# A change to a kernel

A Trainium2 kernel in raw Bass. Each change is traced through the code before it is run; then its result is given, and at the end why.

## The inputs

The reference program's inputs, by name, type and shape:

~~~text
x: float32 [4, 256, 256]
ctx_512: float32 [4, 256, 64]
L0_attn_Wq: float32 [256, 256]
L0_attn_bq: float32 [256]
L0_attn_Wk: float32 [256, 256]
L0_attn_bk: float32 [256]
L0_attn_Wv: float32 [256, 256]
L0_attn_bv: float32 [256]
L0_attn_Wo: float32 [256, 256]
L0_attn_bo: float32 [256]
L0_xattn_Wq: float32 [64, 64]
L0_xattn_Wk: float32 [64, 64]
L0_xattn_gamma_raw: float32 []
L0_ffn_router_w: float32 [8, 256]
L0_ffn_gate_up_proj: float32 [8, 256, 1024]
L0_ffn_down_proj: float32 [8, 512, 256]
L0_ffn_shared_gate_w: float32 [256, 512]
L0_ffn_shared_up_w: float32 [256, 512]
L0_ffn_shared_down_w: float32 [512, 256]
L1_attn_slope_rate: float32 [16, 1, 1]
L1_attn_w_qkv: float32 [6144, 256]
L1_attn_w_gate: float32 [2048, 256]
L1_attn_w_out: float32 [256, 2048]
L1_attn_norm_w: float32 [2048]
L1_xattn_W: float32 [1, 128]
L1_xattn_b: float32 [1]
L1_ffn_Wg: float32 [2, 256]
L1_ffn_W0a: float32 [512, 256]
L1_ffn_b0a: float32 [512]
L1_ffn_W0b: float32 [256, 512]
L1_ffn_b0b: float32 [256]
L1_ffn_W1a: float32 [512, 256]
L1_ffn_b1a: float32 [512]
L1_ffn_W1b: float32 [256, 512]
L1_ffn_b1b: float32 [256]
~~~

## The kernel

This version passes the check below. Parts that the changes do not touch are left out, as marked.

~~~python
from contextlib import ExitStack
import concourse.bass as bass
from concourse import mybir
from concourse.alu_op_type import AluOpType as ALU
ACT = mybir.ActivationFunctionType
F32 = mybir.dt.float32
F32R = mybir.dt.float32r
U32 = mybir.dt.uint32
I32 = mybir.dt.int32
X = mybir.AxisListType.X
P = 128
B, S, E = 4, 256, 256
T = B * S // P
TB = S // P
K = E // P
H0, D0 = 16, 16
HB = P // D0
C = 64
TOPK = int(S * 0.3)
NEXP, FI = 8, 512
FB = FI // P
NSLOT = T + NEXP - 1
# ... lines 23 to 28 stand in the diff
class Chain:
    def __init__(self, eng, sem, base=0):
        self.eng, self.sem, self.base, self.n = eng, sem, base, 0
    def __call__(self, ins):
        ins.then_inc(self.sem, 1)
        self.n += 1
        self.eng.wait_ge(self.sem, self.base + self.n)
def wait_past(eng, sem, value):
    if not isinstance(value, int) or value > 0:
        eng.wait_ge(sem, value)
def decoder(nc, a, sorted_in, sorted_out, out, STOP=9):
    ctx = ExitStack()
    with ctx:
        base = -(-nc.sbuf_base // 64) * 64
        cursor = [base]
        def sb(name, shape, dt=F32):
            n = 4
            for s in shape[1:]:
                n *= s
            at = cursor[0]
            cursor[0] = at + -(-n // 64) * 64
            assert cursor[0] <= nc.sbuf_usable_end, (name, cursor[0] - nc.sbuf_usable_end)
            return nc.alloc_sbuf_tensor_at(name, shape, dt, offset=at)
# ... lines 52 to 56 left out
        at_xn = cursor[0]
        xn = sb("xn", [P, T, E])
        at_xh = cursor[0]
        xh = sb("xh", [P, K, B * S], F32R)
        at_xl = cursor[0]
        xl = sb("xl", [P, K, B * S], F32R)
        ident = sb("ident", [P, P])
        before = sb("before", [P, P])
        ones = sb("ones", [P, P])
        headmask = sb("headmask", [P, HB])
# ... lines 67 to 74 left out
        top8 = sb("top8", [P, T, 8])
        nmax = sb("nmax", [P, PR, 2])
        psums = sb("psums", [P, 2, TB, H0])
        prec = sb("prec", [P, TB, H0])
        small_end = cursor[0] + 4096
        cursor[0] = small_end
        at_g = cursor[0]
        gu = sb("gu", [P, NEXP, K, 2 * FI])
        at_gu_tail = cursor[0] - 3 * K * 2 * FI * 4
        at_r = cursor[0]
        at_s = cursor[0]
        sgh, sgl, suh, sul = (sb(n, [P, K, FI], F32R) for n in ("sgh", "sgl", "suh", "sul"))
        at_c = cursor[0]
        qT = sb("qT", [P, K, B * S])
        kT = sb("kT", [P, K, B * S])
        v = sb("v", [P, T, E])
        awh = sb("awh", [P, 4, K, E], F32R)
        awl = sb("awl", [P, 4, K, E], F32R)
        alibi = sb("alibi", [P, H0, S])
        at_raw = cursor[0]
        aw = sb("aw", [P, 4, K, E])
        cursor[0] = at_raw
        on = sb("on", [P, TB, E])
# ... lines 98 to 104 stand in the diff
        tanh_sim = sb("tanh_sim", [P, TB, S])
        mask = sb("mask", [P, TB, S])
        span = mask[:, 0, :]
        adj_sum = sb("adj_sum", [P, TB, S])
# ... lines 109 to 118 stand in the diff
        head_raw = sb("head_raw", [P, 2, K, 3 * D1])
        v_raw = sb("v_raw", [P, K, 2 * D1])
        dn = sb("dn", [P, NEXP, FB, E])
        sd = sb("sd", [P, FB, E])
        hT = sb("hT", [P, FB, HALF])
        gate = sb("gate", [P, 2, HALF])
        xg = sb("xg", [P, 3, E])
        xgT = sb("xgT", [P, 2, K, P])
        rgate = sb("rgate", [P, 2, FI])
        rh = sb("rh", [P, 2, FI])
        rhT = sb("rhT", [P, 2, FB, P])
        yb = sb("yb", [P, 2, E])
        at_yg = cursor[0]
        yg = sb("yg", [P, T, E])
        rw = sb("rw", [P, K, NEXP])
        rwh = sb("rwh", [P, K, NEXP], F32R)
        rwl = sb("rwl", [P, K, NEXP], F32R)
        lg = sb("lg", [P, T, NEXP])
        hit = sb("hit", [P, T, NEXP])
        toplg = sb("toplg", [P, T])
        score = sb("score", [P, T])
        which = sb("which", [P, T])
        onehot = sb("onehot", [P, NEXP, T])
        upto = sb("upto", [P, NEXP, T])
        place = sb("place", [P, NEXP, T])
        ntiles = sb("ntiles", [P, NEXP])
        ends = sb("ends", [P, NEXP])
        starts = sb("starts", [P, NEXP])
        slotf = sb("slotf", [P, T])
        slot = sb("slot", [P, T], U32)
        cmp = sb("cmp", [P, NEXP, T])
        cmp2 = sb("cmp2", [1, NSLOT + 1, NEXP])
        tilef = sb("tilef", [1, NSLOT + 1])
        tile_expert = sb("tile_expert", [1, NSLOT + 1], I32)
        end_c = cursor[0]
        cursor[0] = at_yg
        lgT = sb("lgT", [NEXP, B * S])
        cursor[0] = at_s
# ... lines 157 to 160 left out
        cursor[0] = at_g
        heads = sb("heads", [P, H1, B * S])
        cursor[0] = at_c + K * 8 * D1 * 4
        decay = sb("decay", [P, H1, S + P])
        masked = sb("masked", [P, 2, TB, S + P])
        at_q = cursor[0]
# ... lines 167 to 172 left out
        cursor[0] = at_xn
        squares = sb("squares", [P, 2, HALF])
        square_sum = sb("square_sum", [P, 2, HALF])
        cursor[0] = at_q
# ... lines 177 to 184 left out
        assert cursor[0] <= at_q + 8 * B * S * 4
        cursor[0] = at_c + K * 8 * D1 * 4
        fb = sb("fb", [P, 2, FB, E])
        pair = sb("pair", [P, T, S])
        ctx2 = sb("ctx2", [C, B * S])
        ex = sb("ex", [C, 2])
        wj = sb("wj", [C, P])
        eb = sb("eb", [P, 1])
        si = sb("si", [P, T])
        assert cursor[0] <= at_q
        cursor[0] = at_g
        f0 = sb("f0", [P, 2, FB, S])
        f1 = sb("f1", [P, 2, FB, S])
        y0 = sb("y0", [P, TB, E])
        y1 = sb("y1", [P, TB, E])
        choice = sb("choice", [P, TB, 2])
        lg2 = sb("lg2", [P, TB, 2])
        cursor[0] = small_end - 2048
        rev = sb("rev", [P, NEXP])
        steps128 = sb("steps128", [P, T])
        notfirst = sb("notfirst", [P, NEXP, T])
        tile_no = sb("tile_no", [1, NSLOT + 1])
        slopes = sb("slopes", [P, H1])
        nw = sb("nw", [P, H1])
        ms = sb("ms", [P, T])
        rms = sb("rms", [P, T])
        rhalf = sb("rhalf", [P, T])
        x_in = [sem(f"x_in{b}") for b in range(B)]
        aw_in = [sem(f"aw_in{w}") for w in range(4)]
        ctx_in, small_in, shared_in = sem("ctx_in"), sem("small_in"), sem("shared_in")
        gu_in = sem("gu_in")
        consts, const_step = sem("consts"), sem("const_step")
        gam_step = sem("gam_step")
        span_ready, awh_ready, shared_hi = sem("span_ready"), sem("awh_ready"), sem("shared_hi")
        alibi_ready, aw_split, shared_split, bo_added = sem("alibi_ready"), sem("aw_split"), sem("shared_split"), sem("bo_added")
        ln_step = sem("ln_step")
        var_ready, rstd_ready, xn_ready = sem("var_ready"), sem("rstd_ready"), sem("xn_ready")
        xT_ready, xh_ready, xl_ready = sem("xT_ready"), sem("xh_ready"), sem("xl_ready")
        ctx_qk, ctx_qk_out, sim_ready, sim_out = sem("ctx_qk"), sem("ctx_qk_out"), sem("sim_ready"), sem("sim_out")
        q_ready, k_ready, v_ready = sem("q_ready"), sem("k_ready"), sem("v_ready")
        q_out, k_out, v_out = sem("q_out"), sem("k_out"), sem("v_out")
        qm_ready, s_ready, max_ready, p_ready = sem("qm_ready"), sem("s_ready"), sem("max_ready"), sem("p_ready")
        pT_ready, pT_out, pv_ready = sem("pT_ready"), sem("pT_out"), sem("pv_ready")
        o_out, oT_ready, oh_ready, ol_ready, wo_ready = (sem(n) for n in ("o_out", "oT_ready", "oh_ready", "ol_ready", "wo_ready"))
        epi_step, topk_step, tanh_ready, adj_ready, adjT_ready, adj_summed, mask_step = (
            sem(n) for n in ("epi_step", "topk_step", "tanh_ready", "adj_ready", "adjT_ready", "adj_summed", "mask_step"))
        ln3_step = sem("ln3_step")
        rw_in, sd_in, dn_in, zeroed = sem("rw_in"), sem("sd_in"), sem("dn_in"), sem("zeroed")
        lgT_out = sem("lgT_out")
        rw_split, logits_ready, route_step, top_ready, score_ready = (sem(n) for n in ("rw_split", "logits_ready", "route_step", "top_ready", "score_ready"))
# ... lines 235 to 246 left out
        v_in = sem("v_in")
        w_split, distance_ready, slopes_negated, powers_ready, decay_ready = (
            sem(n) for n in ("w_split", "distance_ready", "slopes_negated", "powers_ready", "decay_ready"))
        qd_ready, kd_ready, vd_ready, gd_ready = sem("qd_ready"), sem("kd_ready"), sem("vd_ready"), sem("gd_ready")
        qd_out, kd_out, vd_out, gd_out = sem("qd_out"), sem("kd_out"), sem("vd_out"), sem("gd_out")
        scores_ready, masked_ready, head_ready, head_out, squared, square_added = (
            sem(n) for n in ("scores_ready", "masked_ready", "head_ready", "head_out", "squared", "square_added"))
        wo_scaled, ms_ready, rms_step, rms_ready, y1_ready, y1_added = (
            sem(n) for n in ("wo_scaled", "ms_ready", "rms_step", "rms_ready", "y1_ready", "y1_added"))
        ex_ready, pair_ready, si_out, pair_out, fa_split, fg_split = (
            sem(n) for n in ("ex_ready", "pair_ready", "si_out", "pair_out", "fa_split", "fg_split"))
        fa_in = [sem(f"fa_in{i}") for i in range(2)]
        fg_in, facol_in = sem("fg_in"), sem("facol_in")
        ln45_step = sem("ln45_step")
        up_ready, f0_out, f1_out, f_ready, f_step, choice_step, x_final = (
# ... lines 262 to 269 stand in the diff
        SHARED_AT = (69, 73, 75, 77)
        SLOPES = [2.0 ** (-0.5 * (i + 1)) for i in range(H0)]
        def batch_at(n, offset):
            b, rest = divmod(n - offset, H0)
            return b - 1 if rest == 0 and 1 <= b <= B else None
        block = ctx.enter_context(nc.Block())
        def flat(ap):
            return ap.rearrange("p a b -> p (a b)")
        @block.sync
        def _(sp):
            xv = a["x"].rearrange("b (t p) e -> b p t e", p=P)
            sp.dma_start(ctxT[:], a["ctxT"]).then_inc(ctx_in, 16)
            sp.dma_start(xw[:], a["xw"]).then_inc(ctx_in, 16)
            for b in range(B):
                sp.dma_start(x[:, TB * b:TB * b + TB, :], xv[b]).then_inc(x_in[b], 16)
            for w in range(4):
                sp.dma_start(aw[:, w, :, :], a["aw"][w].rearrange("(k p) n -> p k n", p=P)).then_inc(aw_in[w], 16)
            sp.dma_start(bcol[:], a["abcol"]).then_inc(small_in, 16)
            sp.dma_start(brow[:], a["abrow"].rearrange("(o r) n -> o r n", o=1).broadcast_to([P, 2, E])).then_inc(small_in, 16)
# ... lines 289 to 297 stand in the diff
            sp.wait_ge(consts, 1)
            for j in range(NSLOT):
# ... lines 300 to 306 stand in the diff
                sp.dma_start(dn[:, e], a["dn"][e].rearrange("(f p) n -> p f n", p=P)).then_inc(dn_in, 16)
            def load_tile(j):
                wait_past(sp, xg_turned, j - 2)
                sp.dma_start(xg[:, j % 3, :], sorted_in[j * P:(j + 1) * P, :]).then_inc(xg_in[j % 3], 16)
            sp.wait_ge(scattered, 16 * T)
            for j in range(3):
                load_tile(j)
            for j in range(NSLOT):
                if j + 3 < NSLOT:
                    load_tile(j + 3)
                sp.wait_ge(y_out, j + 1)
                sp.dma_start(sorted_out[j * P:(j + 1) * P, :], yb[:, j % 2, :]).then_inc(y_stored[j % 2], 16)
            if STOP <= 3:
                sp.wait_ge(done, 1)
                sp.dma_start(out.rearrange("b (t p) e -> p (b t) e", p=P), x[:]).then_inc(out_done, 16)
                sp.wait_ge(out_done, 16)
                return
            sp.dma_start(slopes[:], a["slopes"].broadcast_to([P, H1])).then_inc(slopes_in, 16)
            sp.dma_start(nw[:], a["nw"]).then_inc(nw_in, 16)
            def load_head(h, i):
                if not isinstance(h, int) or h >= 2:
                    sp.wait_ge(w_split, h - 1)
                sp.dma_start(head_raw[:, i], a["heads"][ds(h, 1)].rearrange("o p k n -> p (o k) n")).then_inc(head_in[i], 16)
            def load_v(h):
# ... lines 331 to 333 left out
                sp.dma_start(v_raw[:], a["vpairs"][ds(pair_no, 1)].rearrange("o p k n -> p (o k) n")).then_inc(v_in, 16)
# ... lines 335 to 346 left out
            sp.dma_start(eb[:], a["eb"].broadcast_to([P, 1])).then_inc(late_in, 16)
# ... lines 348 to 356 left out
            sp.dma_start(fbrow[:], a["fbrow"].rearrange("(o r) n -> o r n", o=1).broadcast_to([P, 2, E])).then_inc(facol_in, 16)
# ... lines 358 to 368 left out
        def _(pool):
            step = Chain(pool, const_step)
            step(pool.memset(ones[:], 1.0))
            pool.memset(mhalf[:], -0.5)
            pool.memset(zero_row[:], 0.0)
            pool.affine_select(ident[:], ones[:], [[-1, P]], ALU.is_equal, 0.0, base=0, channel_multiplier=1)
            step(pool.memset(headmask[:], -1.0 / D0 ** 0.5))
            step(pool.affine_select(headmask[:], headmask[:], [[-D0, HB]], ALU.is_ge, 0.0, base=0, channel_multiplier=1))
            pool.affine_select(headmask[:], headmask[:], [[D0, HB]], ALU.is_ge, 0.0, base=D0 - 1, channel_multiplier=-1)
            pool.iota(rev[:], [[-1, NEXP]], base=NEXP, channel_multiplier=0, allow_small_or_imprecise_dtypes=True)
            pool.iota(steps128[:], [[P, T]], base=0, channel_multiplier=0, allow_small_or_imprecise_dtypes=True)
            pool.iota(tile_no[:], [[1, NSLOT + 1]], base=0, channel_multiplier=0, allow_small_or_imprecise_dtypes=True)
            step(pool.memset(notfirst[:], 1.0))
            pool.memset(notfirst[:, :, 0:1], 0.0)
            pool.affine_select(before[:], ones[:], [[1, P]], ALU.is_gt, 0.0, base=0, channel_multiplier=-1)\
                .then_inc(consts, 1)
            step(pool.iota(span[:], [[-1, S]], base=P, channel_multiplier=1, allow_small_or_imprecise_dtypes=True))
            pool.affine_select(span[:], span[:], [[-1, S]], ALU.is_ge, BIG, base=P, channel_multiplier=1)\
                .then_inc(span_ready, 1)
            def root(n, slot):
                pool.wait_ge(var_ready, n + 1)
                pool.tensor_tensor(rstd[:, slot], ve[:, slot], mhalf[:], ALU.pow).then_inc(rstd_ready, 1)
            root(0, 0)
            root(1, 1)
            root(2, 0)
            root(3, 1)
            for w in range(4):
                pool.wait_ge(awh_ready, w + 1)
                pool.tensor_tensor(awl[:, w], aw[:, w], awh[:, w].bitcast(F32), ALU.subtract).then_inc(aw_split, 1)
            def split_shared(i):
                w, part, k = i // (2 * K), i // K % 2, i % K
                hi, lo = ((sgh, sgl), (suh, sul))[w]
                if part == 0:
                    pool.tensor_tensor(hi[:, k], shared_raw[:, w, k], ones[:, 0:1].broadcast_to([P, FI]), ALU.mult)\
                        .then_inc(shared_hi, 1)
                else:
                    pool.wait_ge(shared_hi, w * K + K)
                    pool.tensor_tensor(lo[:, k], shared_raw[:, w, k], hi[:, k].bitcast(F32), ALU.subtract)\
                        .then_inc(shared_split, 1)
            def roots_of(b, n):
                pool.wait_ge(var_ready, b * 2 + B + 1 + n)
                pool.tensor_tensor(rstd[:, 0], ve[:, 0], mhalf[:], ALU.pow).then_inc(rstd_ready, 1)
            for n in range(STEPS + TAIL):
                b, h = divmod(n, H0)
# ... lines 413 to 427 stand in the diff
                        split_shared(h // 2)
                for offset in (15, 17):
                    if batch_at(n, offset) is not None:
                        roots_of(batch_at(n, offset), offset // 17)
            pool.wait_ge(rw_in, 16)
            step(pool.tensor_copy(rwh[:], rw[:]))
            pool.tensor_tensor(rwl[:], rw[:], rwh[:].bitcast(F32), ALU.subtract).then_inc(rw_split, 1)
            pool.wait_ge(zeroed, 16 * NSLOT)
            pool.wait_ge(slot_ready, 1)
            for t in range(T):
                pool.wait_ge(xs_ready, t + 1)
                pool.indirect_dma_start(out=sorted_in, out_offset=bass.IndirectOffsetOnAxis(ap=slot[:, t:t + 1], axis=0),
                                        in_=xn[:, t, :], in_offset=None).then_inc(scattered, 16)
            for i in range(2):
                pool.wait_ge(y_stored[i], 16 * ((NSLOT + 1 - i) // 2))
            for t in range(T):
                pool.indirect_dma_start(out=yg[:, t, :], out_offset=None, in_=sorted_out,
                                        in_offset=bass.IndirectOffsetOnAxis(ap=slot[:, t:t + 1], axis=0))\
                    .then_inc(yg_in[t // TB], 16)
            if STOP <= 3:
                return
            pool.wait_ge(y_ready, NSLOT)
            pool.iota(distance[:, 0:S], [[1, S]], base=0, channel_multiplier=-1, allow_small_or_imprecise_dtypes=True)
            step(pool.iota(distance[:, S:S + P], [[1, P]], base=0, channel_multiplier=-1, allow_small_or_imprecise_dtypes=True))
            pool.tensor_scalar(distance[:], distance[:], 0.0, None, ALU.max).then_inc(distance_ready, 1)
            for b in range(B):
                root(3 * B + b, b % 2)
            def split_head(h, i):
# ... lines 456 to 462 left out
                pool.tensor_tensor(wh[:, i].rearrange("p k n -> p (k n)"), head_raw[:, i].rearrange("p k n -> p (k n)"),
                                   ones[:, 0:1].broadcast_to([P, K * 3 * D1]), ALU.mult).then_inc(whi_ready, 1)
                pool.wait_ge(whi_ready, h + 1)
                pool.tensor_tensor(wl[:, i], head_raw[:, i], wh[:, i].bitcast(F32), ALU.subtract).then_inc(w_split, 1)
            def split_v(h):
# ... lines 468 to 470 left out
                pool.tensor_tensor(vh[:].rearrange("p k n -> p (k n)"), v_raw[:].rearrange("p k n -> p (k n)"),
                                   ones[:, 0:1].broadcast_to([P, K * 2 * D1]), ALU.mult).then_inc(vhi_ready, 2)
                pool.wait_ge(vhi_ready, h + 2)
                pool.tensor_tensor(vl[:], v_raw[:], vh[:].bitcast(F32), ALU.subtract).then_inc(v_split, 2)
            def add_squares(h):
                for half in range(2):
                    pool.wait_ge(squared, 2 * h + half + 1)
                    pool.tensor_tensor(square_sum[:, half], square_sum[:, half], squares[:, half], ALU.add)\
# ... lines 479 to 483 left out
            pool.affine_select(decay[:, :, 0:S], decay[:, :, 0:S], [[0, H1], [1, S]], ALU.is_ge, 0.0, base=0, channel_multiplier=-1)
            pool.affine_select(decay[:, :, S:S + P], decay[:, :, S:S + P], [[0, H1], [1, P]], ALU.is_ge, 0.0, base=0,
                               channel_multiplier=-1).then_inc(decay_ready, 1)
            pool.wait_ge(xl_ready, 3 * B)
            step(pool.memset(square_sum[:], 0.0))
            pool.wait_ge(wo_in, 16)
            pool.wait_ge(nw_in, 16)
            step(pool.tensor_scalar(nw[:], nw[:], 0.5, None, ALU.mult))
            pool.tensor_tensor(wo[:], wo[:], nw[:].unsqueeze(2).broadcast_to([P, H1, E]), ALU.mult).then_inc(wo_scaled, 1)
# ... lines 493 to 509 left out
            for i in range(2):
                pool.wait_ge(fa_in[i], 16)
                step(pool.tensor_copy(fah[:, i], fa[:, i]))
                pool.tensor_tensor(fal[:, i], fa[:, i], fah[:, i].bitcast(F32), ALU.subtract).then_inc(fa_split, 1)
            if STOP == 4:
                return
            for b in range(B):
                root(4 * B + 2 * b, b % 2)
                root(4 * B + 2 * b + 1, b % 2)
                if b == 0 and STOP > 5:
                    pool.wait_ge(fg_in, 16)
                    step(pool.tensor_copy(fgh[:], fg[:]))
                    pool.tensor_tensor(fgl[:], fg[:], fgh[:].bitcast(F32), ALU.subtract).then_inc(fg_split, 1)
        @block.vector
        def _(dve):
            ln = Chain(dve, ln_step)
            def norm_stats(link, src, slot, n_sem=var_ready):
                for t in range(TB):
                    last = dve.bn_stats(stats[:, slot, t, :], src[t])
                link(last)
                for t in range(TB):
                    last = dve.bn_aggr(mv[:, slot, t, :], stats[:, slot, t, :])
                link(last)
                dve.tensor_scalar(ve[:, slot, :], mv[:, slot, :, 1], EPS, None, ALU.add).then_inc(var_ready, 1)
            def normalise(dst, src, slot):
                for t in range(TB):
                    last = dve.tensor_scalar(dst[t], src[t], mv[:, slot, t, 0:1], rstd[:, slot, t:t + 1],
                                             ALU.subtract, ALU.mult)
                return last
            def tiles(buf, b):
                return [buf[:, TB * b + t, :] for t in range(TB)]
            def low_part(n, b):
# ... lines 542 to 563 stand in the diff
                    norm_stats(ln, tiles(x, b), b % 2)
                if b >= 1:
                    dve.wait_ge(rstd_ready, b)
                    normalise(tiles(xn, b - 1), tiles(x, b - 1), (b - 1) % 2).then_inc(xn_ready, TB)
            dve.wait_ge(small_in, 48)
            low_part(0, 0)
# ... lines 570 to 576 stand in the diff
            gs = Chain(dve, gam_step, 1)
            dve.wait_ge(gam_step, 1)
            gs(dve.tensor_scalar(gam[:, 1:2], gam[:, 1:2], 1.0, None, ALU.add))
            gs(dve.reciprocal(gam[:, 2:3], gam[:, 1:2]))
            dve.tensor_scalar(gam[:, 1:2], gam[:, 2:3], -1.0, 1.0, ALU.mult, ALU.add)
            gs(dve.tensor_scalar(gam[:, 3:4], gam[:, 2:3], 0.25, None, ALU.mult))
            def sparse_adjacency(b):
                at = (TOPK - 1) % 8
                dve.wait_ge(topk_step, (b + 1) * TOPK_LINKS)
                for t in range(TB):
                    last = dve.tensor_scalar(mask[:, t, :], sim[:, ds(b * TB + t, 1), :], top8[:, b * TB + t, at:at + 1], None,
                                             ALU.is_ge)
                last.then_inc(mask_step, 1)
                dve.wait_ge(mask_step, b + 1)
                dve.wait_ge(tanh_ready, b + 1)
                dve.scalar_tensor_tensor(flat(adj[:]), flat(tanh_sim[:]), 1.0, flat(mask[:]), ALU.add, ALU.mult)\
                    .then_inc(adj_ready, 1)
            def epilogue(b, part, link):
                xb = x[:, ds(b * TB, TB), :]
                if part == 0:
                    dve.wait_ge(p_ready, b * H0 + H0)
                    link(dve.reciprocal(prec[:], psums[:, b % 2]))
                    dve.wait_ge(pv_ready, b * H0 + H0)
                    dve.tensor_tensor(on[:].rearrange("p t (h d) -> p (t h) d", h=H0),
                                      ps[4 + b % 2][:].rearrange("p (a d) -> p a d", d=D0),
                                      flat(prec[:]).unsqueeze(2).broadcast_to([P, TB * H0, D0]),
                                      ALU.mult).then_inc(o_out, 1)
                elif part == 1:
                    dve.wait_ge(oh_ready, b + 1)
                    dve.tensor_tensor(flat(ol[:]), ps[7][:], flat(oh[:]).bitcast(F32), ALU.subtract).then_inc(ol_ready, 1)
                elif part == "adjacency":
# ... lines 608 to 614 stand in the diff
                    norm_stats(link, [x[:, ds(b * TB + t, 1), :] for t in range(TB)], 0)
                elif part == 3:
                    dve.wait_ge(rstd_ready, b * 2 + B + 1)
                    link(normalise([on[:, t, :] for t in range(TB)], [x[:, ds(b * TB + t, 1), :] for t in range(TB)], 0))
                    link(dve.scalar_tensor_tensor(xb, on[:], gam[:, 1:2], xb, ALU.mult, ALU.add))
                    link(dve.scalar_tensor_tensor(xb, adj_sum[:], gam[:, 3:4], xb, ALU.mult, ALU.add))
                    norm_stats(link, [x[:, ds(b * TB + t, 1), :] for t in range(TB)], 0)
                else:
                    dve.wait_ge(rstd_ready, b * 2 + B + 2)
                    normalise([xn[:, ds(b * TB + t, 1), :] for t in range(TB)],
                              [x[:, ds(b * TB + t, 1), :] for t in range(TB)], 0).then_inc(xn_ready, TB)
            def shared_hidden(i):
                dve.wait_ge(sgate_ready, i + 1)
                wait_past(dve, sdown_ready, (i // FB) * 2)
                dve.tensor_tensor(hT[:, i % FB, :], ps[2 + 2 * (i % 2)][:], gate[:, i % 2, :], ALU.mult)\
                    .then_inc(sh_ready, 1)
            def shared_added(b):
                dve.wait_ge(sdown_ready, b + 1)
                dve.tensor_tensor(x[:, TB * b:TB * b + TB, :], ps[5 + b % 2][:].rearrange("p (t e) -> p t e", t=TB),
                                  x[:, TB * b:TB * b + TB, :], ALU.add).then_inc(sdown_added, 1)
            link = Chain(dve, epi_step)
            for n in range(STEPS + TAIL):
                b, h = divmod(n, H0)
                for offset, part in ((6, 0), (9, 1), (11, "adjacency"), (13, 2), (15, 3), (17, 4)):
                    if batch_at(n, offset) is not None:
                        epilogue(batch_at(n, offset), part, link)
                if batch_at(n, 21) is not None:
                    low_part(B + batch_at(n, 21), batch_at(n, 21))
                if n in SHARED_AT:
                    shared_hidden(SHARED_AT.index(n))
                if n >= STEPS:
                    continue
                dve.wait_ge(s_ready, n + 1)
                wait_past(dve, pT_ready, n - PR + 1)
                if b == 0:
                    dve.wait_ge(alibi_ready, h + 1)
                bank = ps[SCORE_BANKS[n % 3]]
                dve.tensor_tensor_reduce(pr[:, n % PR, 0:P], bank[:, 0:P], alibi[:, h, P:2 * P], 1.0, 3.0e38,
                                         ALU.add, ALU.min, nmax[:, n % PR, 0:1])
                dve.tensor_tensor_reduce(pr[:, n % PR, P:3 * P], bank[:, P:3 * P], alibi[:, h, :], 1.0, 3.0e38,
# ... lines 655 to 661 stand in the diff
            dve.tensor_copy(lgT[:, HALF:2 * HALF], ps[7][0:NEXP, :]).then_inc(lgT_out, 1)
            link = Chain(dve, route_step)
            dve.wait_ge(logits_ready, 2)
            link(dve.tensor_copy(lg[:], ps[0][:, 0:T * NEXP].rearrange("p (t e) -> p t e", t=T)))
            dve.tensor_reduce(toplg[:], lg[:], X, ALU.max).then_inc(top_ready, 1)
            dve.wait_ge(top_ready, 1)
            link(dve.tensor_tensor(hit[:], lg[:], toplg[:].unsqueeze(2).broadcast_to([P, T, NEXP]), ALU.is_equal))
            link(dve.tensor_tensor(hit[:], hit[:], rev[:].unsqueeze(1).broadcast_to([P, T, NEXP]), ALU.mult))
            link(dve.tensor_reduce(which[:], hit[:], X, ALU.max))
            dve.tensor_tensor(onehot[:].rearrange("p e t -> p t e"), rev[:].unsqueeze(1).broadcast_to([P, T, NEXP]),
                              which[:].unsqueeze(2).broadcast_to([P, T, NEXP]), ALU.is_equal).then_inc(onehot_ready, 1)
            dve.wait_ge(counts_ready, 1)
            total = ps[0][:, 128:128 + T * NEXP]
            link(dve.tensor_tensor_scan(flat(upto[:]), flat(notfirst[:]), total, 0.0, ALU.mult, ALU.add))
            link(dve.tensor_tensor(flat(place[:]), flat(upto[:]), total, ALU.subtract))
            link(dve.tensor_tensor(flat(place[:]), ps[0][:, 64:64 + T * NEXP], flat(place[:]), ALU.add))
            link(dve.tensor_tensor(cmp[:], upto[:, :, T - 1:T].broadcast_to([P, NEXP, T]),
                                   steps128[:].unsqueeze(1).broadcast_to([P, NEXP, T]), ALU.is_gt))
            link(dve.tensor_reduce(ntiles[:], cmp[:], X, ALU.add))
            link(dve.tensor_tensor_scan(ends[:], ones[:, 0:NEXP], ntiles[:], 0.0, ALU.mult, ALU.add))
            link(dve.tensor_tensor(starts[:], ends[:], ntiles[:], ALU.subtract))
            link(dve.scalar_tensor_tensor(place[:], starts[:].unsqueeze(2).broadcast_to([P, NEXP, T]), float(P), place[:],
                                          ALU.mult, ALU.add))
            link(dve.tensor_tensor(place[:], place[:], onehot[:], ALU.mult))
            link(dve.tensor_reduce(slotf[:], place[:].rearrange("p e t -> p t e"), X, ALU.add))
            dve.tensor_copy(slot[:], slotf[:]).then_inc(slot_ready, 1)
            link(dve.tensor_tensor(cmp2[:], ends[0:1, :].unsqueeze(1).broadcast_to([1, NSLOT + 1, NEXP]),
                                   tile_no[:].unsqueeze(2).broadcast_to([1, NSLOT + 1, NEXP]), ALU.is_le))
            link(dve.tensor_reduce(tilef[:], cmp2[:], X, ALU.add))
# ... lines 691 to 722 left out
            def add_routed(b):
                dve.wait_ge(yg_in[b], 16 * TB)
                dve.wait_ge(sdown_added, b + 1)
                dve.tensor_tensor(x[:, TB * b:TB * b + TB, :], x[:, TB * b:TB * b + TB, :],
                                  yg[:, TB * b:TB * b + TB, :], ALU.add).then_inc(yg_added, 1)
# ... lines 728 to 736 left out
            def mask_scores(h, i):
                for p in range(2):
                    dve.wait_ge(scores_ready, 2 * h + p + 1)
                    wait_past(dve, head_ready, 2 * h + p - 1)
                    dve.tensor_tensor(masked[:, p], banks[:, 4:6, 0:S + P],
                                      decay[:, ds(h, 1), :].broadcast_to([P, TB, S + P]), ALU.mult).then_inc(masked_ready, 1)
            def gate_head(h, i):
                dve.wait_ge(gd_out, h + 1)
                for p in range(2):
                    dve.wait_ge(head_ready, 2 * h + p + 1)
                    dve.scalar_tensor_tensor(heads[:, ds(h, 1), p * HALF:(p + 1) * HALF], gd[:, i, p * HALF:(p + 1) * HALF],
                                             1.0, ps[6 + p][:], ALU.add, ALU.mult).then_inc(head_out, 1)
# ... lines 749 to 760 left out
            dve.tensor_scalar(ms[:], ps[2][:, 0:T], 1.0 / (H1 * D1), 1e-6, ALU.mult, ALU.add).then_inc(rms_step, 1)
# ... lines 762 to 764 left out
            dve.tensor_scalar(si[:], ps[3][:, 0:T], eb[:, 0:1], None, ALU.add).then_inc(si_out, 1)
            dve.wait_ge(rms_ready, 1)
            l45 = Chain(dve, ln45_step)
            def add_linear(b):
                dve.wait_ge(y1_ready, b + 1)
                for t in range(TB):
                    last = dve.scalar_tensor_tensor(x[:, TB * b + t, :], ps[b % 2][:, t * E:(t + 1) * E],
                                                    rms[:, TB * b + t:TB * b + t + 1], x[:, TB * b + t, :], ALU.mult, ALU.add)
# ... lines 773 to 779 left out
            def add_pair(b):
# ... lines 781 to 783 left out
                l45(dve.scalar_tensor_tensor(xb, xn[:, TB * b:TB * b + TB, :], 1.0 - 0.6, xb, ALU.mult, ALU.add))
                dve.wait_ge(pair_out, TB * b + TB)
                l45(dve.scalar_tensor_tensor(xb, pair[:, TB * b:TB * b + TB, :], 0.6, xb, ALU.mult, ALU.add))
# ... lines 787 to 795 left out
            def relu_hidden(b):
                dve.wait_ge(up_ready, 2 * b + 2)
                wait_past(dve, f_ready, 2 * b - 2)
                for m in range(FB):
                    last = dve.tensor_scalar(f1[:, b % 2, m, :], ps[4 + m // 2][:, (m % 2) * S:(m % 2 + 1) * S],
                                             facol[:, FB + m:FB + m + 1], 0.0, ALU.add, ALU.max)
                last.then_inc(f1_out, 1)
            def combine(b):
                link = Chain(dve, f_step, 3 * b)
                dve.wait_ge(f_ready, 2 * b + 2)
                brow2 = fbrow[:, 0:1, :].broadcast_to([P, TB, E]), fbrow[:, 1:2, :].broadcast_to([P, TB, E])
                link(dve.tensor_tensor(y0[:], ps[2][:].rearrange("p (t e) -> p t e", t=TB), brow2[0], ALU.add))
                link(dve.tensor_tensor(y1[:], ps[3][:].rearrange("p (t e) -> p t e", t=TB), brow2[1], ALU.add))
                for t in range(TB):
                    last = dve.scalar_tensor_tensor(x[:, TB * b + t, :], y0[:, t, :], choice[:, t, 0:1],
                                                    x[:, TB * b + t, :], ALU.mult, ALU.add)
                link(last)
                for t in range(TB):
                    last = dve.scalar_tensor_tensor(x[:, TB * b + t, :], y1[:, t, :], choice[:, t, 1:2],
                                                    x[:, TB * b + t, :], ALU.mult, ALU.add)
                last.then_inc(x_final, 1)
            def choose(b):
# ... lines 818 to 822 left out
                ch(dve.tensor_scalar(choice[:, :, 1:2], choice[:, :, 0:1], -1.0, 1.0, ALU.mult, ALU.add))
# ... lines 824 to 841 left out
        def _(act):
# ... lines 843 to 846 left out
            def distances(first, last):
                for h in range(first, last):
# ... lines 849 to 862 left out
            def project_out(b):
                for bank, s_in, dst, s_out, col in ((0, q_ready, qT, q_out, 0), (1, k_ready, kT, k_out, K)):
                    act.wait_ge(s_in, b + 1)
                    for k in range(K):
                        last = act.activation(dst[:, k, b * S:(b + 1) * S], ps[bank][:, k * S:(k + 1) * S], ACT.Identity,
# ... lines 868 to 870 left out
            for i in range(B):
                act.wait_ge(sim_ready, i + 1)
                act.activation(sim[:, TB * i:TB * i + TB, :], ps[3 + i][:].rearrange("p (t s) -> p t s", t=TB), ACT.Copy,
# ... lines 874 to 879 left out
            distances(8, H0)
# ... lines 881 to 887 left out
            for n in range(STEPS + TAIL):
                b, h = divmod(n, H0)
# ... lines 890 to 906 left out
                if n < STEPS and h == 8:
                    wait_past(act, adj_ready, b)
                    act.activation(tanh_sim[:], sim[:, ds(b * TB, TB), :], ACT.Tanh, scale=0.5).then_inc(tanh_ready, 1)
# ... lines 910 to 1014 left out
        def _(pe):
            def product3(dst, lh, ll, rh, rl, first, last):
                pe.matmul(dst, lh, rh, start=first, stop=False)
# ... lines 1018 to 1032 left out
            def project(b):
                pe.wait_ge(xl_ready, b + 1)
                cols = slice(b * S, (b + 1) * S)
                for w, bank, s_ready_, s_free in ((0, 0, q_ready, q_out), (1, 1, k_ready, k_out)):
                    pe.wait_ge(aw_split, w + 1)
                    wait_past(pe, s_free, b)
                    for m in range(K):
                        mc = slice(m * P, (m + 1) * P)
                        for k in range(K):
                            last = product3(ps[bank][:, m * S:(m + 1) * S], awh[:, w, k, mc], awl[:, w, k, mc],
# ... lines 1043 to 1054 left out
            for t in range(T):
                mm = pe.matmul(ps[3 + t // TB][:, (t % TB) * S:(t % TB + 1) * S], cQ[:, t * P:(t + 1) * P],
                               cK[:, (t // TB) * S:(t // TB + 1) * S], start=True, stop=True)
                if t % TB == TB - 1:
                    mm.then_inc(sim_ready, 1)
# ... lines 1060 to 1074 left out
                for i in range(TB):
                    for j in range(TB):
                        last = pe.transpose(ps[7][:, (i * TB + j) * P:(i * TB + j + 1) * P],
                                            adj[:, j, i * P:(i + 1) * P], ident[:])
                last.then_inc(adjT_ready, 1)
            def heads_out(b):
                pe.wait_ge(adj_summed, b + 1)
                for t in range(TB):
                    for k in range(K):
                        tc = slice(t * P, (t + 1) * P)
                        last = product3(ps[7][:, t * E:(t + 1) * E], oh[:, k, tc], ol[:, k, tc],
                                        awh[:, 3, k, :], awl[:, 3, k, :], k == 0, k == K - 1)
                last.then_inc(wo_ready, 1)
            def scores(n):
                b, h = divmod(n, H0)
# ... lines 1090 to 1097 stand in the diff
                wait_past(pe, pT_out, n - 1)
                for i in range(3):
                    last = pe.transpose(ps[2 + n % 2][:, i * P:(i + 1) * P], pr[:, n % PR, i * P:(i + 1) * P], ident[:])
                last.then_inc(pT_ready, 1)
            def values(n):
                b, h = divmod(n, H0)
                pe.wait_ge(pT_out, n + 1)
                if h == 0:
                    wait_past(pe, o_out, b - 1)
                c0, bank = h * D0, ps[4 + b % 2]
                pe.matmul(bank[:, c0:c0 + D0], prT[:, n % 2, 0:P], v[:, ds(b * TB, 1), c0:c0 + D0],
                          start=True, stop=True)
                pe.matmul(bank[:, E + c0:E + c0 + D0], prT[:, n % 2, P:2 * P], v[:, ds(b * TB, 1), c0:c0 + D0],
                          start=True, stop=False)
                pe.matmul(bank[:, E + c0:E + c0 + D0], prT[:, n % 2, 2 * P:3 * P], v[:, ds(b * TB + 1, 1), c0:c0 + D0],
# ... lines 1113 to 1117 left out
            def shared_up(i):
                half, m = divmod(i, FB)
                cols, mc = slice(half * HALF, (half + 1) * HALF), slice(m * P, (m + 1) * P)
                wait_past(pe, sh_ready, i - 1)
                for bank, hi, lo in ((1, sgh, sgl), (2, suh, sul)):
                    for k in range(K):
                        last = product3(ps[bank + 2 * (i % 2)][:], hi[:, k, mc], lo[:, k, mc], xh[:, k, cols], xl[:, k, cols],
# ... lines 1125 to 1158 left out
            pe.wait_ge(rw_split, 1)
            pe.wait_ge(xl_ready, 2 * B)
            for half in range(2):
                cols = slice(half * HALF, (half + 1) * HALF)
                for k in range(K):
                    last = product3(ps[7 * half][0:NEXP, :], rwh[:, k, :], rwl[:, k, :], xh[:, k, cols], xl[:, k, cols],
# ... lines 1165 to 1184 left out
            def gate_up(j):
# ... lines 1186 to 1190 left out
                for bank in range(2):
                    for k in range(K):
                        last = pe.matmul(ps[1 + 4 * (j % 2) + bank][:], xgT[:, j % 2, k, :], gu[:, ds(e, 1), k, bank * FI:(bank + 1) * FI],
# ... lines 1194 to 1202 left out
            def down(j, e):
                pe.wait_ge(rhT_out, j + 1)
                wait_past(pe, y_out, j)
                for m in range(FB):
                    last = pe.matmul(ps[4][:, 0:E], rhT[:, j % 2, m, :], dn[:, ds(e, 1), m, :], start=(m == 0), stop=(m == FB - 1))
# ... lines 1208 to 1210 left out
            pe.wait_ge(gu_in, 16 * NEXP)
# ... lines 1212 to 1380 left out
def kernel(**inputs):
# ... lines 1382 to 1391 left out
    arrays = {
# ... lines 1393 to 1399 left out
        "rw": g["L0_ffn_router_w"].T.reshape(K, P, NEXP).transpose(1, 0, 2),
        "gu": g["L0_ffn_gate_up_proj"],
# ... lines 1402 to 1427 left out
~~~

## The check

Each version is built for the chip and then run in the instruction-level simulator with its race detector on. The run must end, and the outputs must be finite and agree with the reference within bounds. A version can fail by a data race, a semaphore race, a deadlock, NaN or inf, wrong values, a read of memory that it has not written, or a refusal by the build. The simulator fills memory that was never written with NaN and refuses most reads of bytes that still belong to an earlier tile.

## Change 1, to the kernel above

~~~diff
--- before.py
+++ after.py
@@ -23,6 +23,7 @@
 HALF = B * S // 2
 H1, D1 = 16, 128
 PR = 6
+QM = 4
 BIG = 1e30
 EPS = 1e-5
 ds = bass.ds
@@ -98,7 +99,6 @@
         oh = sb("oh", [P, K, S], F32R)
         ol = sb("ol", [P, K, S], F32R)
         adj = sb("adj", [P, TB, S])
-        qm = sb("qm", [P, 2, S])
         pr = sb("pr", [P, PR, 3 * P])
         prT = sb("prT", [P, 2, 3 * P])
         work = sb("work", [P, TB, S])
@@ -109,10 +109,13 @@
         brow = sb("brow", [P, 2, E])
         cursor[0] = at_gu_tail
         sim = sb("sim", [P, T, S])
+        at_ctx = cursor[0]
         ctxT = sb("ctxT", [C, B * S])
         xw = sb("xw", [C, 2, C])
         cQ = sb("cQ", [C, B * S])
         cK = sb("cK", [C, B * S])
+        cursor[0] = at_ctx
+        qm = sb("qm", [P, QM, S])
         cursor[0] = at_xh
         shared_raw = sb("shared_raw", [P, 2, K, FI])
         cursor[0] = at_c
@@ -262,8 +265,9 @@
             sem(n) for n in ("up_ready", "f0_out", "f1_out", "f_ready", "f_step", "choice_step", "x_final"))
         done, out_done = sem("done"), sem("out_done")
         ROUNDS = -(-TOPK // 8)
-        TOPK_LINKS = TB * (2 * ROUNDS - 1)
-        TOPK_DONE = (10, 20, 27, 34, 40)
+        TOPK_PARTS = 2 * ROUNDS - 1
+        TOPK_LINKS = TB * TOPK_PARTS
+        TOPK_DONE = (24, 42, 55, 66, 76)
         STEPS = B * H0
         TAIL = 22
         SCORE_BANKS = (0, 1, 6)
@@ -289,9 +293,6 @@
             sp.dma_start(gam[:, 0:1], a["gamma"].broadcast_to([P, 1])).then_inc(small_in, 16)
             for e in range(NEXP - 3):
                 sp.dma_start(gu[:, e], a["gu"][e].rearrange("(k p) n -> p k n", p=P)).then_inc(gu_in, 16)
-            sp.wait_ge(sim_ready, B)
-            for e in range(NEXP - 2, NEXP):
-                sp.dma_start(gu[:, e], a["gu"][e].rearrange("(k p) n -> p k n", p=P)).then_inc(gu_in, 16)
             sp.wait_ge(v_ready, B)
             sp.dma_start(shared_raw[:, 0], a["sg"].rearrange("(k p) n -> p k n", p=P)).then_inc(shared_in, 16)
             sp.dma_start(shared_raw[:, 1], a["su"].rearrange("(k p) n -> p k n", p=P)).then_inc(shared_in, 16)
@@ -300,7 +301,8 @@
                 sp.dma_start(sorted_in[j * P:(j + 1) * P, :], zero_row[:]).then_inc(zeroed, 16)
             sp.wait_ge(wo_ready, B)
             sp.wait_ge(adj_summed, B)
-            sp.dma_start(gu[:, NEXP - 3], a["gu"][NEXP - 3].rearrange("(k p) n -> p k n", p=P)).then_inc(gu_in, 16)
+            for e in range(NEXP - 3, NEXP):
+                sp.dma_start(gu[:, e], a["gu"][e].rearrange("(k p) n -> p k n", p=P)).then_inc(gu_in, 16)
             sp.dma_start(rw[:], a["rw"]).then_inc(rw_in, 16)
             sp.dma_start(sd[:], a["sd"].rearrange("(f p) n -> p f n", p=P)).then_inc(sd_in, 16)
             for e in range(NEXP):
@@ -413,15 +415,15 @@
                 if n < STEPS:
                     if h == 0:
                         pool.wait_ge(q_out, b + 1)
-                    wait_past(pool, s_ready, n - 1)
-                    pool.tensor_tensor(qm[:, n % 2, :], qT[:, h // HB, ds(b * S, S)],
+                    wait_past(pool, s_ready, n - QM + 1)
+                    pool.tensor_tensor(qm[:, n % QM, :], qT[:, h // HB, ds(b * S, S)],
                                        headmask[:, h % HB:h % HB + 1].broadcast_to([P, S]), ALU.mult)\
                         .then_inc(qm_ready, 1)
-                    if h == 3:
+                    if h in (5, 7):
+                        t = TB * b + (h - 5) // 2
                         pool.wait_ge(small_in, 48)
                         pool.wait_ge(xn_ready, TB * (b + 1))
-                        pool.tensor_tensor(x[:, TB * b:TB * b + TB, :], x[:, TB * b:TB * b + TB, :],
-                                           brow[:, 1:2, :].broadcast_to([P, TB, E]), ALU.add).then_inc(bo_added, 1)
+                        pool.tensor_tensor(x[:, t, :], x[:, t, :], brow[:, 1, :], ALU.add).then_inc(bo_added, 1)
                     if b == 1 and h == 0:
                         pool.wait_ge(shared_in, 32)
                     if b == 1 and h % 2 == 0:
@@ -542,22 +544,21 @@
                 dve.wait_ge(xh_ready, n + 1)
                 dve.tensor_tensor(xl[:, :, b * S:(b + 1) * S], ps[7][:].rearrange("p (k s) -> p k s", k=K),
                                   xh[:, :, b * S:(b + 1) * S].bitcast(F32), ALU.subtract).then_inc(xl_ready, 1)
-            def topk_round(b, r):
-                base = b * TOPK_LINKS + 2 * TB * r
+            def topk_part(b, r):
+                base = b * TOPK_LINKS + TB * r
                 if r == 0:
                     dve.wait_ge(sim_out, b + 1)
-                wait_past(dve, topk_step, base)
                 for j in range(TB):
-                    left = sim[:, b * TB + j, :] if r == 0 else work[:, j, :]
-                    dve.max(top8[:, b * TB + j, :], left).then_inc(topk_step, 1)
-                if r < ROUNDS - 1:
-                    for j in range(TB):
-                        left = sim[:, b * TB + j, :] if r == 0 else work[:, j, :]
-                        dve.wait_ge(topk_step, base + 1 + j)
+                    left = sim[:, b * TB + j, :] if r < 2 else work[:, j, :]
+                    if r % 2 == 0:
+                        wait_past(dve, topk_step, base if j == 0 else 0)
+                        dve.max(top8[:, b * TB + j, :], left).then_inc(topk_step, 1)
+                    else:
+                        dve.wait_ge(topk_step, base - 1 + j)
                         dve.match_replace(work[:, j, :], top8[:, b * TB + j, :], left, -3.0e38).then_inc(topk_step, 1)
-            def topk_rounds(first, last):
+            def topk_parts(first, last):
                 for r in range(first, last):
-                    topk_round(*divmod(r, ROUNDS))
+                    topk_part(*divmod(r, TOPK_PARTS))
             for b in range(B + 1):
                 if b < B:
                     dve.wait_ge(x_in[b], 16)
@@ -570,7 +571,7 @@
             for b in range(B):
                 if b + 1 < B:
                     low_part(b + 1, b + 1)
-                topk_rounds(TOPK_DONE[0] * b // B, TOPK_DONE[0] * (b + 1) // B)
+                topk_parts(TOPK_DONE[0] * b // B, TOPK_DONE[0] * (b + 1) // B)
                 dve.wait_ge(v_ready, b + 1)
                 dve.tensor_tensor(v[:, TB * b:TB * b + TB, :], ps[2][:].rearrange("p (t e) -> p t e", t=TB),
                                   brow[:, 0:1, :].broadcast_to([P, TB, E]), ALU.add).then_inc(v_out, 1)
@@ -608,7 +609,7 @@
                     dve.wait_ge(adjT_ready, b + 1)
                     dve.tensor_tensor(flat(adj_sum[:]), ps[7][:], flat(adj[:]), ALU.add).then_inc(adj_summed, 1)
                 elif part == 2:
-                    dve.wait_ge(bo_added, b + 1)
+                    dve.wait_ge(bo_added, TB * (b + 1))
                     dve.wait_ge(wo_ready, b + 1)
                     ins = dve.tensor_tensor(xb, ps[7][:].rearrange("p (t e) -> p t e", t=TB), xb, ALU.add)
                     link(ins)
@@ -655,7 +656,7 @@
                                          ALU.add, ALU.min, nmax[:, n % PR, 1:2]).then_inc(max_ready, 1)
                 if h < H0 - 2:
                     first, n_rounds = TOPK_DONE[b], TOPK_DONE[b + 1] - TOPK_DONE[b]
-                    topk_rounds(first + n_rounds * h // (H0 - 2), first + n_rounds * (h + 1) // (H0 - 2))
+                    topk_parts(first + n_rounds * h // (H0 - 2), first + n_rounds * (h + 1) // (H0 - 2))
                 elif h == H0 - 2:
                     sparse_adjacency(b)
             dve.wait_ge(logits_ready, 1)
@@ -1090,8 +1091,8 @@
                 pe.wait_ge(qm_ready, n + 1)
                 wait_past(pe, max_ready, n - 2)
                 bank = ps[SCORE_BANKS[n % 3]]
-                pe.matmul(bank[:, 0:P], qm[:, n % 2, 0:P], kT[:, h // HB, ds(b * S, P)], start=True, stop=True)
-                pe.matmul(bank[:, P:3 * P], qm[:, n % 2, P:2 * P], kT[:, h // HB, ds(b * S, S)],
+                pe.matmul(bank[:, 0:P], qm[:, n % QM, 0:P], kT[:, h // HB, ds(b * S, P)], start=True, stop=True)
+                pe.matmul(bank[:, P:3 * P], qm[:, n % QM, P:2 * P], kT[:, h // HB, ds(b * S, S)],
                           start=True, stop=True).then_inc(s_ready, 1)
             def turn_probs(n):
                 pe.wait_ge(p_ready, n + 1)
~~~

### Trace

1. The diff in order.
 - `QM = 4` is new.
 - `qm` [P,2,S] leaves the chain between `adj` and `pr`; every later buffer of that chain drops 2048 bytes.
 - `qm` [P,4,S] is placed at `at_ctx`, over `ctxT`.
 - The top-k constants count parts: `TOPK_PARTS`, `TOPK_LINKS`, `TOPK_DONE`.
 - The sync queue drops the early `gu[6]`, `gu[7]` loads and issues 5, 6 and 7 after `wo_ready` and `adj_summed`.
 - Pool rotates `qm` by 4 and adds `brow` to `x` in two instructions, at h = 5 and 7.
 - DVE runs `topk_part` in place of `topk_round` and waits `bo_added` for TB*(b+1).
 - PE reads `qm[:, n % QM]`.

2. Rotation of `qm`. Pool at n waits `s_ready` for n-3, then writes slot n%4. That slot's last reader is scores(n-4), whose completion makes `s_ready` n-3. At n=3 the wait is skipped; at n=4 it is 1; at n=63 it is 60. PE waits `qm_ready` n+1 before reading the same slot. The four slots close.

3. Does `qm` at its new address meet live bytes? The tail is 3·2·1024·4 = 24576 bytes: `sim` takes 8192 (`gu[5]`), and `at_ctx` begins `gu[6]`. `qm` takes 4·256·4 = 4096, exactly the size of `ctxT`, so `cQ` and `cK` are clear. `ctxT` feeds the products behind `cQ` and `cK`; their exact lines are left out. Pool writes `qm` first after `q_out` 1, which follows `q_ready`. Per the Trainium skill's TensorE page, matmuls start and complete in program order, so earlier PE reads are covered if those products precede project(0); the omitted call order decides that. Nothing printed contradicts it.

4. The late `gu` loads. Before: 5 + 2 + 1 = 8 DMAs. After: 5 + 3 = 8, so `pe.wait_ge(gu_in, 16 * NEXP)` is still met. The loads overwrite `sim` and `qm`. The wait on `wo_ready` B needs heads_out(3), and the `adj_summed` wait comes after the last mask and tanh, which read `sim`. The last scores(63) gives its result long before heads_out(3) through p, pv and o. Closed.

5. Top-k counts. TOPK = 76, ROUNDS = 10, so 19 parts and 38 links per batch; 4·19 = 76 matches the last `TOPK_DONE`.
 - Part 0 runs two `max`: links 1, 2.
 - Part 1 has base 2: waits 1 and 2, links 3, 4.
 - Part 2 has base 4: waits 4, so both replaced `work` tiles are done.
 - Part 18 has base 36: waits 36, links 37, 38.
 - Batch 1, part 0 has base 38 and waits 38.
 - Batch 1, part 1 has base 40 and waits 39, so the last read of `work` from batch 0 is done.
 `sparse_adjacency(b)` runs at h=14 when `TOPK_DONE[b+1]` = 42, 55, 66, 76 parts are issued, against 19, 38, 57, 76 needed. No hang here. The pre-loop takes 24 parts, so it enters batch 1 and waits `sim_out` 2; ACT's printed loop produces all four in one run.

6. `bo_added`. For each b, h=5 gives t = 2b and h=7 gives t = 2b+1: two increments a batch, eight in all. DVE waits 2(b+1). Both follow `xn_ready` TB*(b+1), so the normalising reads of `x` are finished. The operands are SBUF [P,256] on Pool, which is legal. Closed.

7. The 2048-byte shift. Which aliases move? The chain from `at_c`, in bytes after the change: `qT` 0, `kT` 8192, `v` 16384, `awh` 24576, `awl` 32768, `alibi` 40960 to 57344, `on` 57344, `oh` 59392, `ol` 61440, `adj` 63488 to 65536, `pr` 65536 to 74752, `prT` to 77824, `work` to 79872, `tanh_sim` to 81920, `mask` to 83968, `adj_sum` 83968 to 86016, `brow` 86016 to 88064. Raw `aw` covers 57344 to 65536, so `pr` just clears it.
 Before the change `mask` was 83968 to 86016 and `adj_sum` 86016 to 88064.

8. The second chain, also from `at_c`: `head_raw` to 6144, `v_raw` to 8192, `dn` to 40960, `sd` to 45056, `hT` to 53248, `gate` to 57344, `xg` to 60416, `xgT` to 62464, `rgate` to 66560, `rh` to 70656, `rhT` to 74752, `yb` to 76800, `yg` to 84992, then `rw` 84992 to 85056, `rwh` to 85120, `rwl` to 85184. So `rw` used to lie on `mask` and now lies inside `adj_sum`, on all 128 partitions.

9. Is the `rw` load ordered after the last read of `adj_sum`? The sync queue does `sp.wait_ge(wo_ready, B)`, `sp.wait_ge(adj_summed, B)`, three `gu` DMAs, then `sp.dma_start(rw[:], a["rw"])`. `adj_summed` 4 marks the write of `adj_sum` for b=3, at n = 64+11 = 75. The last read is in part 3 at n = 64+15 = 79: `link(dve.scalar_tensor_tensor(xb, adj_sum[:], gam[:, 3:4], xb, ALU.mult, ALU.add))`. Part 2, `rstd_ready` and two links lie between, and `wo_ready` 4 is met before part 2 even starts. No semaphore raised after that read is waited on by the sync queue before the load. The three `gu` DMAs in front give no order either. The suspicion stands: DMA write against DVE read.
 With `mask` there, the wait sufficed: its last read produced `adj_ready`, which precedes `adj_summed`.

10. Follow-on in the same place: Pool waits `rw_in`, then writes `rwh` at 85056 and `rwl` at 85120, also inside `adj_sum`. Pool's stream does wait `var_ready` for the part 3 statistics through `roots_of` at offset 17, which comes after the read, so those two are ordered. Only the DMA is loose.

11. `brow` now lies under `onehot`'s tail and the buffers through `tile_expert` (end 87872). Those are written by DVE after part 2 of b=3 waited `bo_added` 8, and DVE's own reads of `brow` come far earlier. The `yg` tail at 83968 to 84992 also meets `adj_sum`, but its gathers wait for `y_stored`, far later. Closed.

12. Weighing. Rotation, top-k counts and load counts hold. One fault is present on every schedule: the `rw` DMA and the b=3 read of `adj_sum` share 64 bytes per partition with nothing ordering them. A race detector should report it whatever the timing; corrupted values would be a secondary effect. The forecast is a data race.

Verdict before the run: it fails with a data race (chance of passing: 4 in 100).

### Result

The version failed with a data race.

~~~text
RaceCondition: Single-core race (core 0)
READ(adj_sum_90) without proper synchronization with prior op WRITE(rw_112) that updates rw_in to 16, but this READ only waited on rw_in >= 0. The prior op is SDMA packets on HWDGE queue of SP (qSPDynamicHW) engines 0,1,2,3,4,5,6,7,8,9,10,11,12,13,14,15 (#38 on engine 0).
Prior Instruction I-223 :  SP DMACopy out=[dt.float32@rw_112_set:[[16, 128], [1, 16]]] in=[dt.float32@in_rw_set:[[16, 128], [1, 16]]] queue=qSPDynamicHW mode=Copy oob_is_err=True cce_op=AluOpType.bypass single_packet=False ant_dge_precooked=True  update:S[rw_in]+=16
Current Instruction I-1573 : DVE TensorScalarPtr wait:S[epi_step]>=33 out=[dt.float32@x_49_set+1536:[[2048, 128], [1, 512]]] in=[dt.float32@adj_sum_90_set:[[512, 128], [1, 512]], dt.float32@gam_63_set+3:[[4, 128], [1, 1]], dt.float32@x_49_set+1536:[[2048, 128], [1, 512]]] op0=AluOpType.mult reverse0=False op1=AluOpType.add reverse1=False apply_transpose=False is_tensor_scalar_addr=False is_scalar_tensor_tensor=True is_tensor_tensor_scan=False negate_second_output=False  update:S[epi_step]++1
~~~

## Trying a fix

Step 9 of the trace found this fault. The message pairs its two accesses: I-223, the SP load that writes `rw_112` and raises `rw_in`, and I-1573, the DVE read of `adj_sum_90` with `epi_step` at 33. A repair can be a wait that counts that read; `var_ready` 12 does.

~~~diff
--- before.py
+++ after.py
@@ -304,8 +304,9 @@
             for e in range(NEXP - 3, NEXP):
                 sp.dma_start(gu[:, e], a["gu"][e].rearrange("(k p) n -> p k n", p=P)).then_inc(gu_in, 16)
-            sp.dma_start(rw[:], a["rw"]).then_inc(rw_in, 16)
             sp.dma_start(sd[:], a["sd"].rearrange("(f p) n -> p f n", p=P)).then_inc(sd_in, 16)
             for e in range(NEXP):
                 sp.dma_start(dn[:, e], a["dn"][e].rearrange("(f p) n -> p f n", p=P)).then_inc(dn_in, 16)
+            sp.wait_ge(var_ready, 3 * B)
+            sp.dma_start(rw[:], a["rw"]).then_inc(rw_in, 16)
             def load_tile(j):
                 wait_past(sp, xg_turned, j - 2)
~~~

`var_ready` gets four increments before the steps and two per batch; the twelfth is part 3 of b=3, after the chained read of `adj_sum`. The `sd` and `dn` loads go first, so they keep their old waits. `rw_in` is awaited by Pool only after its step loop, so no cycle appears. The risk is a second race hidden by the first, such as `qm` over `ctxT`, whose reader is left out; it looks small. Chance of passing: 88 in 100.

The patched version passed the check.

The run confirms that the wait and the moved load end the reported race and that no other failure of the check lay behind it; nothing was run on a chip. The patch cures the fault and keeps `rw` inside `adj_sum`. It gives up the load's place ahead of `sd` and `dn`. No run tested the wait without that move. The printed lines show no second place to mend.

## Why change 1 failed

A wait on a semaphore frees a buffer only if the counted increment comes after the buffer's last reader. `adj_summed` is raised by the writer of `adj_sum`. Before the change the same wait protected `mask`, which held these addresses: its last read produces `adj_ready`, which precedes `adj_summed`.

The rule comes from code and message. The Trainium skill's DMA page says that DMA engines do not wait on semaphores and that any such wait happens on the issuing sequencer before dispatch, so the wait has to stand in the sync queue ahead of the load. A chip could add scaled `rw` values to `x` in place of scaled `adj_sum` values, since nothing orders the two; whether its timing does so is not run.

The trace in hindsight. Steps 7, 8 and 9 decided the case and hold: the first two supplied the addresses, which recount exactly, and the third set the wait against the last read. The result confirms the pair that step 9 named.

Step 3 rested on left-out lines for the `ctxT` products, step 5 on the unprinted `sim_out` increment, and step 11 on an unprinted `tile_expert` writer. The patched version keeps the `qm` rotation at `at_ctx`, the top-k parts and `tile_expert` under `brow`, and it passes, so those doubts end in the simulator only.

To carry over. When a buffer is taken out of a chain of addresses, recompute which buffers of the other chain now overlap each shifted one. For each write into them, by a DMA or by an engine, check that something orders it after the last read of the new neighbour, not merely after its last write.
